# A change to a kernel

A Trainium2 kernel in raw Bass. Each change is traced through the code before it is run; then its result is given, and at the end why.

## The inputs

The reference program's inputs, by name, type and shape:

~~~text
x: float32 [16, 256, 128]
ctx_1024: float32 [16, 64, 128]
itok_BxS2_0_99: int32 [16, 64]
mask_1x1xSxS2_if1: int32 [1, 1, 256, 64]
mask_Bx1xSxS2_ff1: float32 [16, 1, 256, 64]
L0_xattn_Wq: float32 [128, 128]
L0_xattn_Wk: float32 [128, 128]
L0_xattn_Wv: float32 [128, 128]
L0_xattn_Wo: float32 [128, 128]
L0_xattn_bo: float32 [128]
L0_ffn_ln_g: float32 [128]
L0_ffn_ln_b: float32 [128]
L0_ffn_aw1: float32 [128, 512]
L0_ffn_ab1: float32 [512]
L0_ffn_aw2: float32 [512, 128]
L0_ffn_ab2: float32 [128]
L0_ffn_gate_w: float32 [128, 6]
L0_ffn_gate_b: float32 [6]
L0_ffn_ew1: float32 [6, 128, 256]
L0_ffn_eb1: float32 [6, 256]
L0_ffn_ew2: float32 [6, 256, 128]
L0_ffn_eb2: float32 [6, 128]
L0_ffn_gens: float32 [4, 128, 128]
L0_ffn_gc_w: float32 [256, 1]
L0_ffn_gc_b: float32 [1]
L1_xattn_Wq: float32 [128, 128]
L1_xattn_bq: float32 [128]
L1_xattn_Wk: float32 [128, 128]
L1_xattn_bk: float32 [128]
L1_xattn_Wv: float32 [128, 128]
L1_xattn_bv: float32 [128]
L1_xattn_Wo: float32 [128, 128]
L1_xattn_bo: float32 [128]
L1_ffn_Wg: float32 [128, 16]
L1_ffn_W1: float32 [16, 128, 256]
L1_ffn_b1: float32 [16, 256]
L1_ffn_W2: float32 [16, 256, 128]
L1_ffn_b2: float32 [16, 128]
L2_xattn_wq: float32 [128, 128]
L2_xattn_bq: float32 [128]
L2_xattn_wk: float32 [128, 128]
L2_xattn_bk: float32 [128]
L2_xattn_wv: float32 [128, 128]
L2_xattn_bv: float32 [128]
L2_xattn_wo: float32 [128, 128]
L2_xattn_bo: float32 [128]
L2_ffn_q_node_w: float32 [15, 128]
L2_ffn_q_node_b: float32 [15]
L2_ffn_q_w1: float32 [16, 128, 64]
L2_ffn_q_b1: float32 [16, 64]
L2_ffn_q_w2: float32 [16, 64, 128]
L2_ffn_q_b2: float32 [16, 128]
L2_ffn_k_node_w: float32 [15, 128]
L2_ffn_k_node_b: float32 [15]
L2_ffn_k_w1: float32 [16, 128, 64]
L2_ffn_k_b1: float32 [16, 64]
L2_ffn_k_w2: float32 [16, 64, 128]
L2_ffn_k_b2: float32 [16, 128]
L2_ffn_v_node_w: float32 [15, 128]
L2_ffn_v_node_b: float32 [15]
L2_ffn_v_w1: float32 [16, 128, 64]
L2_ffn_v_b1: float32 [16, 64]
L2_ffn_v_w2: float32 [16, 64, 128]
L2_ffn_v_b2: float32 [16, 128]
L3_xattn_Wq: float32 [16, 128, 8]
L3_xattn_bq: float32 [16, 8]
L3_xattn_Wk: float32 [16, 128, 8]
L3_xattn_bk: float32 [16, 8]
L3_xattn_Wv: float32 [16, 128, 8]
L3_xattn_bv: float32 [16, 8]
L3_xattn_Wo: float32 [128, 128]
L3_xattn_bo: float32 [128]
L3_ffn_weight_int8: int8 [128, 128]
L3_ffn_weight_scale: float32 [128, 1]
L3_ffn_bias: float32 [128]
~~~

## The kernel

This version passes the check below. Parts that the changes do not touch are left out, as marked.

~~~python
from contextlib import ExitStack
import concourse.bass as bass
from concourse import mybir
F32 = mybir.dt.float32
F32R = mybir.dt.float32r
BF16 = mybir.dt.bfloat16
I32 = mybir.dt.int32
I8 = mybir.dt.int8
ALU = mybir.AluOpType
ACT = mybir.ActivationFunctionType
AX = mybir.AxisListType
P = 128
B, S, SK = 16, 256, 64
T = B * S // P
TB = S // P
# ... lines 16 to 20 left out
EPS = 1e-5
NEG = -1e9
def need(eng, sem, value):
    if not isinstance(value, int) or value > 0:
        eng.wait_ge(sem, value)
def need_apart(eng, sem, value, tick):
    if not isinstance(value, int) or value > 0:
        eng.wait_ge(sem, value)
        eng.sem_inc(tick, 1)
class Chain:
    def __init__(self, eng, sem):
        self.eng, self.sem, self.n = eng, sem, 0
    def __call__(self, ins, base=0):
# ... lines 34 to 37 left out
    lo, hi, rows = layout[name]
# ... lines 39 to 41 left out
        self.nc, self.ctx, self.A, self.lay = nc, ctx, A, layouts
        self.X = self.sb("X", [P, T, P])
        self.MV = self.sb("MV", [P, T, 2])
        self.RS = self.sb("RS", [P, T])
        self.RR = self.sb("RR", [P, T])
        self.pack = {}
    def sb(self, name, shape, dt=F32):
        return self.ctx.enter_context(self.nc.sbuf_tensor(name, shape, dt))
    def gpsimd_dma_sem(self, name):
        return self.ctx.enter_context(self.nc.semaphore(name))
    def w(self, pack, name):
        lo, hi, rows = self.lay[pack][name]
        return self.pack[pack][0:rows, lo:hi]
class Stage:
    def __init__(self, core, name):
        self.core, self.name, self.nc = core, name, core.nc
# ... lines 58 to 64 left out
    def sb(self, name, shape, dt=F32):
        return self.stack.enter_context(self.nc.sbuf_tensor(f"{self.name}_{name}", shape, dt))
    def ps(self, name, shape, dt=F32):
        return self.stack.enter_context(self.nc.psum_tensor(f"{self.name}_{name}", shape, dt))
# ... lines 69 to 83 left out
def token_scales(core, st, var, out, tag, at=slice(0, T)):
    ve = st.sb(f"ve{tag}", [P, T])
    sd = st.sb(f"sd{tag}", [P, T])
    nt = st.sb(f"nt{tag}", [P, T])
    s_ve, s_sd, s_own = st.sem(f"ve{tag}"), st.sem(f"sd{tag}"), st.sem(f"rs{tag}")
    def on_scalar(act):
        act.wait_ge(s_ve, 1)
        act.activation(sd[:, at], ve[:, at], ACT.Sqrt).then_inc(s_sd, 1)
    def on_vector(dve):
        dve.tensor_scalar(ve[:, at], var[:, at], EPS, None, ALU.add).then_inc(s_ve, 1)
        dve.wait_ge(s_sd, 1)
        link = Chain(dve, s_own)
        link(dve.reciprocal(out[:, at], sd[:, at]))
        link(dve.tensor_tensor(nt[:, at], ve[:, at], out[:, at], ALU.mult))
        link(dve.tensor_tensor(nt[:, at], nt[:, at], out[:, at], ALU.mult))
        link(dve.tensor_scalar(nt[:, at], nt[:, at], -0.5, 1.5, ALU.mult, ALU.add))
        link(dve.tensor_tensor(out[:, at], out[:, at], nt[:, at], ALU.mult))
    return on_scalar, on_vector
DONE = T - 4
READY, LATE = slice(0, DONE), slice(DONE, T)
def stack_rows(key_mask):
    first = 3 * HR + (3 if key_mask else 0)
# ... lines 106 to 108 left out
def prep_parts(core, L, key_mask, st, pk, pv, between=None):
    KS, VB = core.KS[L], core.VB[L]
# ... lines 111 to 114 left out
    last = stack_rows(key_mask)[1]
    def on_tensor(pe):
        if key_mask:
            pe.wait_ge(s_c, 1)
        for n in range(2):
            ctx = kc[:, 8 * n:8 * n + 8, :] if key_mask else c2[:, 8 * n:8 * n + 8, 0, :]
            for g in range(NQ):
                need(pe, s_l, NQ * n + g - 1)
                pe.matmul(pk[g % 2][0:3 * HR, :], w("wk3")[:, 3 * HR * g:3 * HR * g + 3 * HR], ctx, start=True, stop=True).then_inc(s_k, 1)
        for b in range(B):
            pe.matmul(pv[b // 4][:, P * (b % 4):P * (b % 4) + P], c2[:, b, :, :], w("wv"), start=True, stop=True).then_inc(s_v, 1)
# ... lines 126 to 137 left out
    def on_vector(dve, done=None):
        if key_mask:
            keep = core.keep[:].rearrange("p (b k) -> p b k", k=SK)
            dve.tensor_tensor(kc[:], c2[:, :, 0, :], keep, ALU.mult).then_inc(s_c, 1)
        else:
            dve.wait_ge(s_z, 1)
        if key_mask:
            dve.tensor_scalar(KS[3 * HR:3 * HR + 3, :, :], core.itok[3 * HR:3 * HR + 3, :].unsqueeze(1).to_broadcast([3, NQ, B * SK]), 0.0,
                              core.w("mha0", "neg3")[3 * HR:3 * HR + 3, :], ALU.is_equal, ALU.mult)
        lo = slice(HR, 2 * HR)
        for n in range(2):
            for g in range(NQ):
                dve.wait_ge(s_kt, NQ * n + g + 1)
                kl = KS[lo, g, 512 * n:512 * n + 512]
                dve.scalar_tensor_tensor(kl, pk[g % 2][lo, :], w("bk3")[lo, g:g + 1], kl, ALU.add, ALU.subtract).then_inc(s_l, 1)
                if between is not None:
                    between(dve, NQ * n + g)
        if key_mask:
            for n in range(2, 4):
                dve.wait_ge(s_v, 4 * n + 4)
                for h in range(2):
                    q = slice(64 * h, 64 * h + 64)
                    dve.tensor_copy(VB[q, 4 * n:4 * n + 4, :, h * HD:h * HD + HD], values_of(pv[n], q, h))
            return
        bv = w("bv").rearrange("p (c h d) -> p c h d", h=2, d=HD)
        for h in range(2):
            q = slice(64 * h, 64 * h + 64)
            for n in range(4):
                dve.wait_ge(s_v, 4 * n + 4)
                src = values_of(pv[n], q, h)
                dst = VB[q, 4 * n:4 * n + 4, :, h * HD:h * HD + HD]
                for bb in range(4):
                    ins = dve.tensor_tensor(dst[:, bb], src[:, bb], bv[q, :, h, :], ALU.add)
        ins.then_inc(done, 1)
# ... lines 172 to 181 left out
def prep_mha(core, L, key_mask, statistics=False):
    with Stage(core, f"prep{L}") as st:
        pk = [st.ps(f"pk{n}", [P, 512])[:] for n in range(2)]
# ... lines 185 to 187 left out
            bn, s_bn = st.sb("bn", [P, GT * NG // 2, 6]), st.sem("bn")
# ... lines 189 to 199 left out
        on_tensor, on_scalar, on_vector, _ = prep_parts(core, L, key_mask, st, pk, pv, between)
# ... lines 201 to 220 left out
    sb = lambda name, shape, dt=F32: stack.enter_context(core.nc.sbuf_tensor(f"{name}{L}", shape, dt))
    mask.keep, mask.any_word = mask.raw if mask.raw.dtype == F32 else sb("keep", [P, n, SK]), sb("any_word", [1, 1], I32)
def mask_parts(core, L, mask, st, pm):
    lo, lor = st.sb(f"lo{L}", [P, P]), st.sb(f"lor{L}", [1, 1])
    s_m, s_t, s_own = st.sem(f"mask_m{L}"), st.sem(f"mask_t{L}"), st.sem(f"mask_own{L}")
    def on_tensor(pe):
        pe.wait_ge(s_m, 1)
        pe.transpose(pm, lo[:], core.w("ctx", "ident")).then_inc(s_t, 1)
    def on_vector(dve):
        link = Chain(dve, s_own)
        dve.memset(lo[:], 1.0)
        link(dve.tensor_scalar(mask.keep[:], mask.raw[:], 0.0, None, ALU.not_equal))
        dve.tensor_reduce(lo[:, 0:1], mask.keep[:], AX.XY, ALU.min).then_inc(s_m, 1)
        dve.wait_ge(s_t, 1)
        link(dve.tensor_reduce(lor[:], pm[0:1, :], AX.X, ALU.min))
        dve.tensor_scalar(mask.any_word[:], lor[:], -1.0, 1.0, ALU.mult, ALU.add)
# ... lines 237 to 245 left out
        self.core = core
# ... lines 247 to 259 left out
        self.half = lambda t, h: t[:, W * h:W * h + W]
# ... lines 261 to 310 left out
        act.activation(out, self.gens, ACT.Copy, scale=2.0 ** -SQUARINGS / (TAYLOR - k)).then_inc(self.s_part, 1)
    def on_vector(self, dve, link, k):
        half, E, ET = self.half, self.E, self.ET
# ... lines 314 to 354 left out
def mha(core, L, mask=None, key_mask=False, gather=False):
    X, MV, RS = core.X, core.MV, core.RS
    KS, VB = core.KS[L], core.VB[L]
    ident = core.w("ctx", "ident")
# ... lines 359 to 363 left out
    QB, KB, QT = 3, 4, 4
    QS = QT * P
    SC = HD ** -0.5
    with Stage(core, f"mha{L}") as st:
        two = lambda name, shape, dt=F32: [st.sb(f"{name}{u}", shape, dt) for u in range(2)]
        xh = st.sb("xh", [P, QT, P])
# ... lines 370 to 372 left out
        nm = st.sb("nm", [P, T, H])
        nx = two("nx", [P, TB, NQ, 2, NH], F32R)
        nT = two("nT", [2 * H, S], F32R)
        PT = [core.XH[:, 16 * u:16 * u + 16, :].rearrange("p (c t) d -> p c (t d)", c=CH) for u in range(2)]
        OT = two("OT", [P, 2, S])
        if key_mask:
            xT, at, aT = st.sb("xT", [P, QS]), st.sb("at", [P, P]), two("aT", [P, P])
# ... lines 380 to 383 left out
        rc, bn = two("rc", [P, CH, 2]), two("bn", [P, 6])
        NB = st.sb("NB", [P, T])
        ve, sd, nt = (st.sb(n, [P, T]) for n in ("ve", "sd", "nt"))
# ... lines 387 to 414 left out
        LD, LM, LW = 16 * 3, 16, 16 * 2
# ... lines 416 to 425 left out
        live = lambda t: 0 <= t < T
# ... lines 427 to 700 left out
        def _(dve):
# ... lines 702 to 715 left out
                    dve.tensor_reduce(nm[:, t, :], pS[:], AX.X, ALU.max, negate=True).then_inc(s["nm"], 1)
# ... lines 717 to 755 left out
                        dve.tensor_tensor(X[:, x, :], pY, X[:, x, :], ALU.add).then_inc(s["X"], 1)
# ... lines 757 to 772 left out
                        dve.tensor_scalar(ve[:, READY], MV[:, READY, 1], EPS, None, ALU.add).then_inc(s["ve"], 1)
# ... lines 774 to 778 left out
                            dve.tensor_scalar(ve[:, READY], NB[:, READY], EPS, None, ALU.add).then_inc(s["ve"], 1)
# ... lines 780 to 810 left out
            def scales(k):
                lo, hi = groups[k]
                at = slice(QT * lo, QT * hi)
                dve.tensor_scalar(ve[:, at], MV[:, at, 1], EPS, None, ALU.add).then_inc(s["ve"], 1)
                dve.wait_ge(s["sd"], k + 1)
                rs_link(dve.reciprocal(RS[:, at], sd[:, at]))
                rs_link(dve.tensor_tensor(nt[:, at], ve[:, at], RS[:, at], ALU.mult))
                rs_link(dve.tensor_tensor(nt[:, at], nt[:, at], RS[:, at], ALU.mult))
                rs_link(dve.tensor_scalar(nt[:, at], nt[:, at], -0.5, 1.5, ALU.mult, ALU.add))
                rs_link(dve.tensor_tensor(RS[:, at], RS[:, at], nt[:, at], ALU.mult))
                dve.scalar_tensor_tensor(NB[:, at], MV[:, at, 0], -1.0, RS[:, at], ALU.mult, ALU.mult).then_inc(s["nb"], 1)
# ... lines 822 to 833 left out
            else:
                flag = dve.alloc_register(f"masked{L}")
                dve.reg_load(flag, mask.any_word[0:1, 0:1])
                with dve.If_eq(flag, 0):
                    dve.sem_inc(s["G"], TB * B)
# ... lines 839 to 850 stand in the diff
        fn(b, b % 2)
def live(b):
    return not isinstance(b, int) or 0 <= b < B
MARK = -3e38
def prep_top(core):
    w = lambda n: core.w("top", n)
    with Stage(core, "ptop") as st:
        VT = st.sb("VT", [P, B, 2, SK])
        pk, pv, pw = st.ps("pk", [P, 2, 512]), st.ps("pv", [P, 2, 512]), st.ps("pw", [P, 4, 4, P])
# ... lines 860 to 885 left out
def attention_top(core):
    X, MV, RS = core.X, core.MV, core.RS
    ident = core.w("ctx", "ident")
    w = lambda n: core.w("top", n)
    TOP, R8 = 32, 8
    with Stage(core, "top") as st:
        two = lambda name, shape: [st.sb(f"{name}{u}", shape) for u in range(2)]
        xh, xT, qT = two("xh", [P, TB, P]), two("xT", [P, S]), two("qT", [P, S])
        sc, wk, pr = (two(n, [P, TB, SK]) for n in ("sc", "wk", "pr"))
        pk = two("pk", [P, TB, P])
        PT = two("PT", [P, S])
# ... lines 897 to 910 stand in the diff
        def _(pe):
            def x_transposes(b, u):
                need(pe, s["xh"], b + 1)
# ... lines 914 to 916 left out
                ins.then_inc(s["xTp"], 1)
# ... lines 918 to 927 left out
            def slot(b, u):
                if live(b - 1):
                    need(pe, s["pk"], b)
                    need(pe, s["PT"], b - 1)
                    for j in range(TB):
                        ins = pe.transpose(pT[:, P * j:P * j + P], pk[1 - u][:, j, :], ident)
                    ins.then_inc(s["PTp"], 1)
                if live(b - 1):
                    need(pe, s["PT"], b)
                    need(pe, s["X"], b - 1)
                    for j in range(TB):
                        ins = pe.matmul(pY[:, P * j:P * j + P], PT[1 - u][:, P * j:P * j + P], core.VWo[:, b - 1, :], start=True, stop=True)
                    ins.then_inc(s["Y"], 1)
                if live(b + 2):
# ... lines 942 to 952 stand in the diff
                need(act, s["xTp"], b - 1)
                for j in range(TB):
                    t = TB * b + j
                    ins = act.activation(xh[u][:, j, :], X[:, t, :], ACT.Identity, bias=NB[:, bass.ds(t, 1)], scale=RS[:, bass.ds(t, 1)])
                ins.then_inc(s["xh"], 1)
            def x_evac(b, u):
                need(act, s["xTp"], b + 1)
                need(act, s["qp"], b - 1)
                act.activation(xT[u][:], pQ[:, 0:S], ACT.Copy).then_inc(s["xT"], 1)
            def q_evac(b, u):
# ... lines 963 to 968 stand in the diff
                    need(act, s["Y"], b - 2)
                    act.activation(PT[1 - u][:], pT[:, 0:S], ACT.Copy).then_inc(s["PT"], 1)
                if live(b):
                    need(act, s["nm"], b + 1)
                    need(act, s["pk"], b - 1)
                    for j in range(TB):
                        ins = act.activation(pr[u][:, j, :], sc[u][:, j, :], ACT.Exp, bias=nm[u][:, j:j + 1])
                    ins.then_inc(s["P"], 1)
# ... lines 977 to 982 stand in the diff
            act.wait_ge(s["nb"], 1)
            normalise(0, 0)
            normalise(1, 1)
            for b in range(2):
# ... lines 987 to 1009 stand in the diff
            def scaled(b, u):
                need(dve, s["S"], b + 1)
                need(dve, s["P"], b - 1)
                dve.tensor_scalar(sc[u][:], pS[u][:, 0:TB * SK].rearrange("p (t k) -> p t k", t=TB), float(P) ** -0.5, None,
                                  ALU.mult).then_inc(s["sc"], 1)
# ... lines 1015 to 1024 left out
                    dve.tensor_scalar(nm[u][:], m8[u][:, :, 0, 0], -1.0, None, ALU.mult).then_inc(s["nm"], 1)
# ... lines 1026 to 1037 left out
            def final(b, u, step):
# ... lines 1039 to 1046 left out
                if step == 1:
                    need_apart(dve, s["X"], b + 1, s["tick"])
                    for j in range(TB):
# ... lines 1050 to 1062 stand in the diff
                for r in range(TOP // R8):
                    if live(b - 2) and r < 2:
                        final(b - 2, u, 2 * r)
                    if live(b):
                        best8(b, u, r)
                    if live(b - 2) and r < 2:
                        final(b - 2, u, 2 * r + 1)
                    if live(b):
                        mark8(b, u, r)
                if live(b):
                    keep(b, u)
            for u in range(2):
# ... lines 1075 to 1081 stand in the diff
def group_slots(eng, fn):
    fn(0, 0)
    fn(1, 1)
    with eng.Fori(1, NG // 2 - 1) as i:
# ... lines 1086 to 1091 left out
def ffn_moe_rotated(core):
    X, MV, RS = core.X, core.MV, core.RS
    ident = core.w("ctx", "ident")
    w = lambda n: core.w("ffn0", n)
    NP = NE + 2
    with Stage(core, "ffn0") as st:
# ... lines 1098 to 1100 left out
        xh = [st.sb(f"xh{u}", [P, GT, P]) for u in range(2)]
        xT = [st.sb(f"xT{u}", [P, GT * P]) for u in range(2)]
# ... lines 1103 to 1109 left out
        lg, oa, ob, pr = (st.sb(n, [P, GT, NE]) for n in ("lg", "oa", "ob", "pr"))
# ... lines 1111 to 1114 left out
        bn = st.sb("bn", [P, GT, 6])
        mv = st.sb("mv", [P, GT, 2])
        pX, pG, pI, pA = (st.ps(n, [P, 512]) for n in ("pX", "pG", "pI", "pA"))
# ... lines 1118 to 1121 left out
        rs_act, rs_dve = token_scales(core, st, MV[:, :, 1], RS[:], "a", LATE)
# ... lines 1123 to 1129 left out
        def _(pe):
# ... lines 1131 to 1136 left out
            def logits(g, u):
                need(pe, s["xT"], g + 1)
                need(pe, s["wT"], g)
                for j in range(GT):
                    ins = pe.matmul(pG[:, NE * j:NE * j + NE], xT[u][:, P * j:P * j + P], w("gate_w"), start=True, stop=True)
                ins.then_inc(s["lg"], 1)
# ... lines 1143 to 1281 left out
            def split(g, u):
                need(dve, s["xT"], g + 1)
                need(dve, s["H"], 2 * NP * (g - 1))
                dve.tensor_copy(xTh[u][:], xT[u][:]).then_inc(s["hi"], 1)
                need(dve, s["hi"], g + 1)
                dve.tensor_tensor(xTl[u][:], xT[u][:], xTh[u][:], ALU.subtract).then_inc(s["xs"], 1)
            def gating(g, u, part):
                n = [(0, 7, 12)[part]]
                def link(ins):
                    n[0] += 1
                    ins.then_inc(s["own"], 1)
                    dve.wait_ge(s["own"], GATE * g + n[0])
# ... lines 1294 to 1398 left out
N1, H1 = 16, 256
CAP = -(-5 * T * P // (4 * N1))
BITS = 28
NXT = N1 * CAP // P
RING, TR, PIECES = 12, 8, 6
SUB = [(0, P), (P, P), (2 * P, CAP - 2 * P)]
def route_top1(core, masks):
    X, MV, RS = core.X, core.MV, core.RS
    nc = core.nc
    ident = core.w("ctx", "ident")
# ... lines 1409 to 1416 stand in the diff
        upto, resume = (st.sb(n, [P, N1, T], BF16) for n in ("upto", "resume"))
        below, one16 = st.sb("below", [P, P], BF16), st.sb("one16", [P, P], BF16)
# ... lines 1419 to 1421 left out
        t1, t2, t3 = (st.sb(n, [SELP, MIXC], BF16) for n in ("t1", "t2", "t3"))
        mx, sm, vv = (st.sb(n, [P, T]) for n in ("mx", "sm", "vv"))
        found = st.sb("found", [P, 4 * T * N1])
        MT, ones, hit = (found[:, T * N1 * n:T * N1 * n + T * N1] for n in range(3))
        in_row = found[:].bitcast(BF16).rearrange("p (t r) -> p t r", r=P)
        half = lambda lo, n: chosen[:, lo:lo + n // 2].bitcast(BF16)
        in_tile = half(0, T * NXT).rearrange("p (t j) -> p t j", j=NXT)
        of_token = half(T * NXT // 2, 2 * T * NXT).rearrange("p (t k j) -> p t k j", k=2, j=NXT)
        count16, row16, tile16 = st.sb("count16", [P, P], BF16), st.sb("row16", [P, T], BF16), st.sb("tile16", [P, T], BF16)
        slot, token = st.sb("slot", [P, T]), st.sb("token", [P, NXT])
        cand, thr, ge = (st.sb(n, [P, 2]) for n in ("cand", "thr", "ge"))
# ... lines 1433 to 1442 stand in the diff
        c2 = core.w("ctx", "ctxT2").rearrange("p (b r k) -> p b r k", r=2, k=SK)
        kw = lambda L, name: core.w(f"mha{L}", name)
        HALVES = 2 * 4 * NQ
        pV = [pL, pX[0], pX[1], pR]
# ... lines 1447 to 1455 left out
        over_tiles = lambda a: a.unsqueeze(2).to_broadcast(EH_T)
        bt = lambda a: a.unsqueeze(2).to_broadcast(SH)
# ... lines 1458 to 1482 stand in the diff
                pe.matmul(pX[i % 2][stacked, 0:2 * P], kw(L, "wk3")[:, 3 * HR * g:3 * HR * g + 3 * HR], c2[:, 4 * n:4 * n + 4, 0, :],
                          start=True, stop=True).then_inc(s["k"], 1)
# ... lines 1485 to 1517 left out
            pe.wait_ge(s["of"], 1)
            for t in range(T):
                if t % TR == 0:
                    pe.wait_ge(s["row"], t // TR + 1)
                ins = pe.matmul(pM[:, 0:2 * NXT], in_row[:, t, :], of_token[:, t, :, :].rearrange("p k j -> p (k j)"), start=(t == 0), stop=(t == T - 1))
            ins.then_inc(s["tok"], 1)
            for q in range(4, 8):
# ... lines 1525 to 1536 stand in the diff
                L, n, g, at = half_keys(i)
                act.wait_ge(s["k"], i + 1)
                act.activation(core.KS[L][stacked, g, at], pX[i % 2][stacked, 0:2 * P], ACT.Identity, bias=kw(L, "bk3")[stacked, g:g + 1]).then_inc(s["kt"], 1)
# ... lines 1540 to 1552 left out
            for i in range(9, HALVES):
# ... lines 1554 to 1556 left out
                if i == HALVES - 12:
                    act.wait_ge(s["t3"], 1)
                    act.wait_ge(s["t2"], 1)
                    act.activation(t1[:], t2[:], ACT.Identity, scale=part(1)).then_inc(s["t1"], 1)
                if i == HALVES - 8:
                    act.wait_ge(s["piece"], 4)
                    act.wait_ge(s["t1"], 2)
                    act.activation(t2[:], raw_mix, ACT.Identity, scale=part(2)).then_inc(s["t2"], 1)
                keys(i)
        @blk.vector
# ... lines 1567 to 1588 stand in the diff
            link(dve.tensor_reduce(sm[:], ex, AX.X, ALU.add))
            link(dve.reciprocal(vv[:], sm[:]))
            link(dve.tensor_tensor(vv[:], vv[:], mx[:], ALU.mult))
            link(dve.tensor_tensor(oh, ex, bt(mx[:]), ALU.is_equal))
# ... lines 1593 to 1595 left out
            dve.tensor_tensor(mv, oh, bt(vv[:]), ALU.mult).then_inc(s["mvp"], 1)
# ... lines 1597 to 1605 left out
                dve.scalar_tensor_tensor(hit, MT, at, ones, op, ALU.mult, accum_out=cnt[:, 0:1]).then_inc(s["cnt"], 1)
# ... lines 1607 to 1614 left out
                dve.tensor_scalar(thr[:, 0:1], thr[:, 0:1], ge[:, 0:1], None, ALU.add).then_inc(s["thr"], 1)
# ... lines 1616 to 1629 left out
            dve.tensor_scalar(dg[:, 0:N1], ident[0:N1, 0:N1], thr[0:N1, 0:1], None, ALU.mult).then_inc(s["own"], 1)
            link.n += 1
            dve.wait_ge(s["own"], link.n)
            dve.tensor_scalar(dg[:, N1:2 * N1], ident[0:N1, 0:N1], ge[0:N1, 0:1], None, ALU.mult).then_inc(s["dgr"], 1)
# ... lines 1634 to 1639 left out
            dve.tensor_tensor(ca, ca, by_expert(oh), ALU.mult).then_inc(s["eqr"], 1)
# ... lines 1641 to 1651 left out
            dve.tensor_tensor(kp, kp, ranked, ALU.add).then_inc(s["eqr"], 1)
# ... lines 1653 to 1670 left out
            dve.tensor_tensor(of_token[:, :, 1, :], in_tile, count16[:, 0:T].unsqueeze(2).to_broadcast(TJ), ALU.mult).then_inc(s["of"], 1)
# ... lines 1672 to 1688 left out
            dve.tensor_copy(token[:], pM[:, 0:NXT]).then_inc(s["tb"], 1)
            dve.wait_ge(s["tb"], 1)
            dve.scalar_tensor_tensor(core.token[:], pM[:, NXT:2 * NXT], float(P), token[:], ALU.mult, ALU.add).then_inc(s["sl"], 1)
# ... lines 1692 to 1694 left out
        def _(sp):
            A = core.A
            for n in range(2):
                lo, hi, _ = core.lay["tree_full"][f"w{n + 1}"]
                sp.dma_start(raw_w[n], A["tree_full"][:, lo:hi]).then_inc(core.trees_loaded, 16)
# ... lines 1700 to 1712 stand in the diff
            pool.memset(one16[:], 1.0)
            pool.tensor_copy(count16[:], w("counts"))
            pool.tensor_scalar(below[:], w("below"), 1.0, None, ALU.subtract).then_inc(s["bw"], 2)
            pool.memset(resume[:], 1.0).then_inc(s["res"], 1)
            pool.wait_ge(s["res"], 1)
            pool.memset(resume[:, :, 0:1], 0.0).then_inc(s["res"], 1)
            pool.wait_ge(s["res"], 2)
            for n, (high, low) in enumerate(halves):
                pool.wait_ge(s["high"], n + 1)
                pool.tensor_tensor(low[:], raw_w[n], high[:], ALU.subtract).then_inc(s["piece"], 1)
            pool.wait_ge(s["t1"], 1)
            pool.tensor_tensor(raw_mix, raw_mix, t1[:], ALU.subtract).then_inc(s["piece"], 1)
            pool.wait_ge(s["piece"], 3)
            for L in range(2):
                last, KS, VB = stack_rows(False)[1], core.KS[LS[L]], core.VB[LS[L]]
# ... lines 1728 to 1731 left out
                for h in range(2):
                    pool.memset(VB[64 * h:64 * h + 64, :, :, 2 * HD + h:2 * HD + h + 1], 1.0).then_inc(s["fill"], 1)
                    pool.wait_ge(s["fill"], 4 * L + 3 + h)
            pool.wait_ge(s["t2"], 1)
            pool.tensor_tensor(raw_mix, raw_mix, t2[:], ALU.subtract).then_inc(s["piece"], 1)
            pool.wait_ge(s["t1"], 2)
            pool.wait_ge(s["t3"], 1)
            pool.tensor_tensor(t3[:], t3[:], t1[:], ALU.add).then_inc(s["piece"], 1)
            pool.wait_ge(s["t2"], 2)
# ... lines 1741 to 1747 stand in the diff
def run_experts(core):
    X, MV = core.X, core.MV
    ident = core.w("ctx", "ident")
    w = lambda n: core.w("route", n)
    W1, W2 = core.EW1, core.EW2
    with Stage(core, "exp") as st:
        two = lambda name, shape: [st.sb(f"{name}{u}", shape) for u in range(2)]
        xT, hid, ye = two("xT", [P, CAP]), two("hid", [P, 2, CAP]), two("ye", [P, 3, P])
        b2 = st.sb("b2", [P, N1 * P])
        pX = [st.ps(f"pX{u}", [P, 512]) for u in range(2)]
# ... lines 1758 to 1775 left out
        def _(pe):
            def turn(e):
                need(pe, s["xT"], e - 1)
                first = CAP * e
                while first < CAP * e + CAP:
                    j, q = divmod(first, P)
                    n, o = min(P - q, CAP * e + CAP - first), first - CAP * e
                    pe.wait_ge(core.ring_in[j % RING], 16 * (j // RING + 1))
                    ins = pe.transpose(pX[e % 2][:, o:o + n], core.ring[j % RING][q:q + n, :], ident[q:q + n, q:q + n])
                    first += n
                ins.then_inc(s["xTp"], 1)
# ... lines 1787 to 1807 left out
        def _(act):
            for e in range(N1):
                for c in range(2):
                    act.wait_ge(s["H"], 2 * e + c + 1)
                    need(act, s["Yp"], e - 1)
                    act.activation(hid[e % 2][:, c, :], pH[2 * (e % 2) + c][:, 0:CAP], ACT.Gelu_apprx_tanh,
                                   bias=w("b1")[:, 2 * e + c:2 * e + c + 1]).then_inc(s["h"], 1)
# ... lines 1815 to 1819 left out
                dve.tensor_copy(xT[e % 2][:], pX[e % 2][:, 0:CAP]).then_inc(s["xT"], 1)
# ... lines 1821 to 1842 left out
NT, LW, NLEAF = 3, 64, 16
NCH = NLEAF * LW // P
SELP = 64
MIXC = NCH * P + P
BIG = 2.0 ** 100
GT_P = GT * P
NJ = T + NLEAF
# ... lines 1850 to 1852 left out
LB, RB = 4, 3
MAGIC = 1.5 * 2.0 ** 23
def tree_buffers(core, stack):
    sb = lambda name, shape, dt: stack.enter_context(core.nc.sbuf_tensor(name, shape, dt))
    core.w1h, core.w2h = sb("w1h", [P, NCH * P], F32R), sb("w2h", [P, NCH * P], F32R)
    core.w1l, core.w2l = sb("w1l", [P, NCH * P], F32R), sb("w2l", [P, NCH * P], F32R)
    core.mix = sb("mix", [SELP, MIXC], BF16)
# ... lines 1860 to 1868 left out
        self.step = {s: m for m, s in enumerate(dense)}
    def sparse(self, s, lag):
        for n, first in enumerate((self.K0, self.V0)):
# ... lines 1872 to 1874 left out
    def batch(self, s, lag=0):
        b = s - self.S0 - lag
        return b if 0 <= b < B else None
def attention_trees(core):
    X, MV, RS, XH = core.X, core.MV, core.RS, core.XH
    ident = core.w("ctx", "ident")
    w = lambda n: core.w("tree", n)
    SC = float(P) ** -0.5
    at = TreeSlots()
    with Stage(core, "tree") as st:
        two = lambda name, shape, dt=F32: [st.sb(f"{name}{u}", shape, dt) for u in range(2)]
        XQ = st.sb("XQ", [P, 2, T * P])
# ... lines 1887 to 1892 left out
        xs = [st.sb(f"xs{v}", [P, GT, P]) for v in range(RB)]
# ... lines 1894 to 1902 left out
        half = lambda a, lo, n: a[:, lo:lo + n // 2].bitcast(BF16)
        r2 = half(xsT[0], 0, NT * 4 * T).rearrange("p (n l t) -> p n l t", n=NT, t=T)
# ... lines 1905 to 1911 left out
        ones, negb = early[:, 3 * P:3 * P + NLEAF], early[:, 3 * P + NLEAF:3 * P + NLEAF + NT * NLEAF]
        row_of, place = st.sb("row_of", [P, T]), st.sb("place", [P, 2, T], I32)
        found, table = early[0:1, P:P + NJ], st.sb("table", [1, 2 * NJ], I32)
        nm, sm, rc = (st.sb(n, [P, T]) for n in ("nm", "sm", "rc"))
# ... lines 1916 to 2022 left out
            def turn(b):
                pe.wait_ge(s["P"], b + 1)
                need(pe, s["PT"], b)
                for j in range(TB):
                    for n in range(TB):
                        c0 = S * j + P * n
                        ins = pe.transpose(pT[:, c0:c0 + P], pr[b % 2][:, c0:c0 + P], ident)
                ins.then_inc(s["PTp"], 1)
# ... lines 2031 to 2100 left out
            def rows(i):
                n, j0 = i // XG, GT * (i % XG)
                if j0 == 0:
                    act.wait_ge(s_sent[n], 16 * T)
                need(act, s["tr"], i - RB + 1)
                act.dma_start(xs[i % RB][:], core.tx[n][P * j0:P * j0 + GT_P, :].rearrange("(t p) d -> p t d", p=P)).then_inc(s_rows[i % RB], 16)
# ... lines 2107 to 2199 left out
            def split(g):
                u = g % 2
                dve.wait_ge(s["xT"], g + 1)
                need(dve, s["H"], NCH * (g - 1))
                xT = XQ[:, 0, cols_of(GT * g, GT)]
                link(dve.tensor_copy(xTh[u][:], xT))
                dve.tensor_tensor(xTl[u][:], xT, xTh[u][:], ALU.subtract).then_inc(s["xs"], 1)
# ... lines 2207 to 2327 left out
def quantised_linear(core):
# ... lines 2329 to 2331 left out
    with Stage(core, "q8") as st:
        two = lambda name, shape, dt=F32: [st.sb(f"{name}{u}", shape, dt) for u in range(2)]
        W8, idb = st.sb("W8", [P, P], BF16), st.sb("idb", [P, P], BF16)
        XQ = st.sb("XQ", [P, T, P], BF16)
# ... lines 2336 to 2351 left out
            def turn(g):
                pe.wait_ge(s["xq"], g + 1)
                if g >= 2:
                    pe.wait_ge(s["qT"], g - 1)
                for j in range(GT):
                    ins = pe.transpose(pT[g % 2][:, P * j:P * j + P], XQ[:, GT * g + j, :], idb[:])
                ins.then_inc(s["qTp"], 1)
# ... lines 2359 to 2429 left out
def place(core, stack, names):
    for name in names:
        width = max(hi for _, hi, _ in core.lay[name].values())
        core.pack[name] = stack.enter_context(core.nc.sbuf_tensor("w_" + name, [P, width], F32))
# ... lines 2434 to 2444 left out
def load(core):
    A = core.A
    KS, VB = core.KS[0], core.VB[0]
    last = stack_rows(True)[1]
# ... lines 2449 to 2469 left out
def four_layers(nc, A, layouts):
    with ExitStack() as ctx:
# ... lines 2472 to 2484 left out
        core.xd = nc.dram_tensor("expert_rows", [T * P, P], F32, kind="Internal").ap()
        core.ring_in = [core.gpsimd_dma_sem(f"expert_tile_in{n}") for n in range(RING)]
        core.qd = nc.dram_tensor("queries", [2, NG, P, GT * P], F32, kind="Internal").ap()
        core.md = nc.dram_tensor("shifts", [B, 2 * H, S], F32, kind="Internal").ap()
# ... lines 2489 to 2494 stand in the diff
            core.KS[L], core.VB[L] = sb(stack, f"KS{L}", [P, NQ, B * SK], F32R), sb(stack, f"VB{L}", [P, B, CH, VW])
        with ExitStack() as layer0:
# ... lines 2497 to 2499 left out
            with ExitStack() as early:
                place(core, early, ["mha0", "rotg", "rot"])
                core.itok = sb(early, "itok", [P, B * SK], I32)
                core.keep = sb(early, "keep", [P, B * SK])
                attention_buffers(0, early)
                load(core)
# ... lines 2506 to 2514 stand in the diff
            core.trees_loaded, core.experts_loaded = (ctx.enter_context(nc.semaphore(n)) for n in ("trees_loaded", "experts_loaded"))
            for L in (2, 3):
                mask_buffers(core, L, masks[L], stack)
            attention_buffers(3, stack)
            with ExitStack() as trees:
                tree_buffers(core, trees)
                with ExitStack() as layer2:
                    attention_buffers(2, layer2)
                    with ExitStack() as experts:
                        core.EW = sb(experts, "EW", [P, 2 * N1 * H1])
                        core.EW1 = core.EW[:, 0:N1 * H1].rearrange("p (e h) -> p e h", h=H1)
                        core.EW2 = core.EW[:, N1 * H1:2 * N1 * H1].rearrange("p (e c d) -> p e c d", e=N1, c=2)
# ... lines 2527 to 2532 stand in the diff
            mha(core, 3, masks[3])
        quantised_linear(core)
def packs(I):
    import numpy as np
    f = lambda a: np.asarray(a, np.float32)
    row = lambda v, n=1: np.tile(np.asarray(v).reshape(1, -1), (P, n))
# ... lines 2539 to 2549 left out
    def heads(first):
        own = (pidx[:, None] % HR // HD == np.arange(NH)[None]).astype(np.float32)
# ... lines 2552 to 2594 left out
    own = np.where(chosen, trees("b1")[0].reshape(1, -1), np.float32(0))
    first = np.concatenate([np.where(chosen, np.float32(BIG), np.float32(0)), np.zeros((NLEAF, P), np.float32)], 1)
# ... lines 2597 to 2648 left out
~~~

## The check

Each version is built for the chip and then run in the instruction-level simulator with its race detector on. The run must end, and the outputs must be finite and agree with the reference within bounds. A version can fail by a data race, a semaphore race, a deadlock, NaN or inf, wrong values, a read of memory that it has not written, or a refusal by the build. The simulator fills memory that was never written with NaN and refuses most reads of bytes that still belong to an earlier tile.

## Change 1, to the kernel above

~~~diff
--- before.py
+++ after.py
@@ -839,12 +839,12 @@
                     pipeline(False)
                 with dve.If_ne(flag, 0):
                     pipeline(True)
-def batch_slots(eng, fn, lag, last=1):
+def batch_slots(eng, fn, lag, last=1, first=2):
     fn(0, 0)
     fn(1, 1)
-    fn(2, 0)
-    fn(3, 1)
-    with eng.Fori(2, B // 2 - last) as i:
+    for b in range(2, 2 * first):
+        fn(b, b % 2)
+    with eng.Fori(first, B // 2 - last) as i:
         fn(2 * i, 0)
         fn(2 * i + 1, 1)
     for b in range(B - 2 * last, B + lag):
@@ -897,14 +897,19 @@
         m8 = two("m8", [P, TB, TOP // R8, R8])
         NB = st.sb("NB", [P, T])
         nm, sm, rc = two("nm", [P, TB]), two("sm", [P, TB]), two("rc", [P, TB])
-        bn, mv = st.sb("bn", [P, TB, 6]), st.sb("mv", [P, TB, 2])
+        bn, mv = st.sb("bn", [P, TB, 6]), two("mv", [P, TB, 2])
         pQ = st.ps("pQ", [P, 512])
         pS = [st.ps(f"pS{u}", [P, 512]) for u in range(2)]
         pT = st.ps("pT", [P, 512])
         pY = st.ps("pY", [P, 512])
-        names = "xh bo xTp xT qp q S sc top nm P pk PTp PT Y X bn own zero tick none nb".split()
+        names = "xh bo xTp xT qp q S sc top nm P pk PTp PT Y X bn own zero tick none nb fin half r2 x2 x2Tp x2T lg tick2".split()
         s = {n: st.sem(n) for n in names}
-        none = st.sb("none", [P, P])
+        none, halves = st.sb("none", [P, P]), st.sb("halves", [P, TB])
+        rs2, nb2 = two("rs2", [P, TB]), two("nb2", [P, TB])
+        ve, nt = st.sb("ve", [P, TB]), st.sb("nt", [P, TB])
+        x2, x2T = two("x2", [P, TB, P]), two("x2T", [P, S])
+        pX2 = st.ps("pX2", [P, 512])
+        pL = core.pL
         rs_act, rs_dve = token_scales(core, st, MV[:, :, 1], RS[:], "a")
         blk = st.block()
         @blk.tensor
@@ -942,11 +947,26 @@
                     x_transposes(b + 2, u)
                     queries(b + 2, u)
                     scores(b + 2, u)
+                if live(b - 4):
+                    logits(b - 4, u)
+                if live(b - 3):
+                    turn(b - 3, 1 - u)
+            def turn(b, u):
+                need(pe, s["x2"], b + 1)
+                need(pe, s["x2T"], b - 1)
+                for j in range(TB):
+                    ins = pe.transpose(pX2[:, S * u + P * j:S * u + P * j + P], x2[u][:, j, :], ident)
+                ins.then_inc(s["x2Tp"], 1)
+            def logits(b, u):
+                need(pe, s["x2T"], b + 1)
+                for j in range(TB):
+                    ins = pe.matmul(pL[:, bass.ds(N1 * (TB * b + j), N1)], x2T[u][:, P * j:P * j + P], core.w("route", "Wg"), start=True, stop=True)
+                ins.then_inc(s["lg"], 1)
             for b in range(2):
                 x_transposes(b, b)
                 queries(b, b)
                 scores(b, b)
-            batch_slots(pe, slot, 2)
+            batch_slots(pe, slot, 5, first=3)
         @blk.scalar
         def _(act):
             def normalise(b, u):
@@ -963,6 +983,18 @@
                 need(act, s["qp"], b + 1)
                 need(act, s["S"], b - 1)
                 act.activation(qT[u][:], pQ[:, 0:S], ACT.Identity, bias=w("bq")).then_inc(s["q"], 1)
+            def rows(b, u):
+                need(act, s["r2"], b + 1)
+                need(act, s["x2Tp"], b - 1)
+                need(act, core.rows_out[u], 8 * (b - u))
+                for j in range(TB):
+                    t = TB * b + j
+                    ins = act.activation(x2[u][:, j, :], X[:, t, :], ACT.Identity, bias=nb2[u][:, j:j + 1], scale=rs2[u][:, j:j + 1])
+                ins.then_inc(s["x2"], 1)
+            def rows_evac(b, u):
+                need(act, s["x2Tp"], b + 1)
+                need(act, s["lg"], b - 1)
+                act.activation(x2T[u][:], pX2[:, S * u:S * u + S], ACT.Copy).then_inc(s["x2T"], 1)
             def slot(b, u):
                 if live(b - 1):
                     need(act, s["PTp"], b)
@@ -977,6 +1009,10 @@
                 if live(b + 2):
                     x_evac(b + 2, u)
                     q_evac(b + 2, u)
+                if live(b - 4):
+                    rows_evac(b - 4, u)
+                if live(b - 3):
+                    rows(b - 3, 1 - u)
                 if live(b + 3):
                     normalise(b + 3, 1 - u)
             rs_act(act)
@@ -987,23 +1023,50 @@
                 x_evac(b, b)
                 q_evac(b, b)
             normalise(2, 0)
-            batch_slots(act, slot, 2, last=2)
+            batch_slots(act, slot, 5, last=2, first=3)
         @blk.sync
         def _(sp):
             sp.wait_ge(s["none"], 1)
             for q in range(2 * NS // (8 * P)):
                 sorted_rows = core.tx[q % 2].rearrange("(q n p) d -> q p n d", n=8, p=P)
                 sp.dma_start(sorted_rows[q // 2], none[:].unsqueeze(1).to_broadcast([P, 8, P])).then_inc(core.rows_cleared, 16)
+            for b in range(B):
+                sp.wait_ge(s["x2"], b + 1)
+                sp.dma_start(core.xd[S * b:S * b + S, :].rearrange("(t p) d -> p t d", p=P), x2[b % 2][:]).then_inc(core.rows_out[b % 2], 16)
             sp.wait_ge(core.rows_cleared, 16 * (2 * NS // (8 * P)))
+            for u in range(2):
+                sp.wait_ge(core.rows_out[u], 8 * B)
         @blk.gpsimd
         def _(pool):
             pool.memset(none[:], 0.0).then_inc(s["none"], 1)
-            def slot(b):
-                need(pool, s["xh"], b + 1)
-                xs = X[:, bass.ds(TB * b, TB), :]
-                pool.tensor_tensor(xs, xs, w("bo").rearrange("p (t d) -> p t d", t=TB), ALU.add).then_inc(s["bo"], 1)
-            with pool.Fori(0, B) as b:
-                slot(b)
+            pool.memset(halves[:], -0.5).then_inc(s["half"], 1)
+            pool.wait_ge(s["half"], 1)
+            OPS = 7
+            def scales(b, u):
+                n = [0]
+                def link(ins):
+                    n[0] += 1
+                    ins.then_inc(s["half"], 1)
+                    need_apart(pool, s["half"], OPS * b + n[0] + 1, s["tick2"])
+                need(pool, s["x2"], b - 1)
+                need_apart(pool, s["fin"], b + 1, s["tick2"])
+                link(pool.tensor_scalar(ve[:], mv[u][:, :, 1], EPS, None, ALU.add))
+                link(pool.tensor_tensor(rs2[u][:], ve[:], halves[:], ALU.pow))
+                link(pool.tensor_tensor(nt[:], ve[:], rs2[u][:], ALU.mult))
+                link(pool.tensor_tensor(nt[:], nt[:], rs2[u][:], ALU.mult))
+                link(pool.tensor_scalar(nt[:], nt[:], -0.5, 1.5, ALU.mult, ALU.add))
+                link(pool.tensor_tensor(rs2[u][:], rs2[u][:], nt[:], ALU.mult))
+                link(pool.tensor_tensor(nt[:], mv[u][:, :, 0], rs2[u][:], ALU.mult))
+                assert n[0] == OPS
+                pool.tensor_scalar(nb2[u][:], nt[:], -1.0, None, ALU.mult).then_inc(s["r2"], 1)
+            def slot(b, u):
+                if live(b):
+                    need(pool, s["xh"], b + 1)
+                    xs = X[:, bass.ds(TB * b, TB), :]
+                    pool.tensor_tensor(xs, xs, w("bo").rearrange("p (t d) -> p t d", t=TB), ALU.add).then_inc(s["bo"], 1)
+                if live(b - 2):
+                    scales(b - 2, u)
+            batch_slots(pool, slot, 2, first=3)
         @blk.vector
         def _(dve):
             OWN = TB * 2 * (TOP // R8)
@@ -1050,13 +1113,11 @@
                         ins = dve.bn_stats(bn[:, j, :], X[:, TB * b + j, :])
                     ins.then_inc(s["bn"], 1)
                 if step == 2:
-                    need_apart(dve, s["bn"], 2 * b + 1, s["tick"])
+                    need(dve, s["r2"], b - 1)
+                    need_apart(dve, s["bn"], b + 1, s["tick"])
                     for j in range(TB):
-                        ins = dve.bn_aggr(mv[:, j, :], bn[:, j, :])
-                    ins.then_inc(s["bn"], 1)
-                if step == 3:
-                    need(dve, s["bn"], 2 * b + 2)
-                    dve.tensor_scalar(MV[:, bass.ds(TB * b, TB), :], mv[:], 1.0, None, ALU.mult)
+                        ins = dve.bn_aggr(mv[u][:, j, :], bn[:, j, :])
+                    ins.then_inc(s["fin"], 1)
             def slot(b, u):
                 if live(b):
                     scaled(b, u)
@@ -1075,7 +1136,7 @@
                 dve.memset(pk[u][:, :, SK:P], 0.0).then_inc(s["zero"], 1)
             rs_dve(dve)
             dve.scalar_tensor_tensor(NB[:], MV[:, :, 0], -1.0, RS[:], ALU.mult, ALU.mult).then_inc(s["nb"], 1)
-            batch_slots(dve, slot, 2)
+            batch_slots(dve, slot, 2, first=3)
 NROT, NE, EH = 4, 6, 256
 GT = 4
 NG = T // GT
@@ -1409,8 +1470,7 @@
     w = lambda n: core.w("route", n)
     slots = core.slots
     with Stage(core, "route") as st:
-        XH = core.XH
-        xT = [st.sb(f"xT{u}", [P, GT * P]) for u in range(2)]
+        pL = core.pL
         chosen = st.sb("chosen", [P, 4 * T * N1])
         ex, oh, mv = (chosen[:, T * N1 * n:T * N1 * n + T * N1].rearrange("p (t e) -> p t e", e=N1) for n in range(3))
         ca, kp = (st.sb(n, [P, N1, T], BF16)[:] for n in ("ca", "kp"))
@@ -1433,10 +1493,9 @@
         cnt, same = st.sb("cnt", [P, 2], F32R), st.sb("same", [P, P], F32R)
         dg, rows = st.sb("dg", [N1, 2 * N1]), st.sb("rows", [P, 2 * N1])
         pX = [st.ps(f"pX{u}", [P, 512]) for u in range(2)]
-        pL, pM, pC, pP, pR = (st.ps(n, [P, 512]) for n in ("pL", "pM", "pC", "pP", "pR"))
-        names = "xh xTp xT L own cnt tot thr dx ex mvp MTp rowsp dgr eqr ca prf ones sl xd high piece t1 t2 t3 bw mix same res k kt lo fill v vb of row tok tb".split()
+        pM, pC, pP, pR = (st.ps(n, [P, 512]) for n in ("pM", "pC", "pP", "pR"))
+        names = "own cnt tot thr dx ex mvp MTp rowsp dgr eqr ca prf ones sl back high piece t1 t2 t3 bw mix same res k kt lo fill v vb of row tok tb".split()
         s = {n: st.sem(n) for n in names}
-        rs_act, rs_dve = token_scales(core, st, MV[:, :, 1], RS[:], "a")
         mask_prep = [mask_parts(core, L, masks[L], st, pC[:, P * (L - 2):P * (L - 2) + P]) for L in (2, 3)]
         halves = [(w1, w2) for w1, w2 in ((core.w1h, core.w1l), (core.w2h, core.w2l))]
         LS = (2, 3)
@@ -1458,25 +1517,8 @@
         be = lambda a: a.unsqueeze(1).to_broadcast(SH)
         @blk.tensor
         def _(pe):
-            def turn(g):
-                pe.wait_ge(s["xh"], g + 1)
-                if g >= 2:
-                    pe.wait_ge(s["xT"], g - 1)
-                for j in range(GT):
-                    ins = pe.transpose(pX[g % 2][:, P * j:P * j + P], XH[:, GT * g + j, :], ident)
-                ins.then_inc(s["xTp"], 1)
-            turn(0)
-            for g in range(NG):
-                if g + 1 < NG:
-                    turn(g + 1)
-                pe.wait_ge(s["xT"], g + 1)
-                for j in range(GT):
-                    at = (GT * g + j) * N1
-                    ins = pe.matmul(pL[:, at:at + N1], xT[g % 2][:, P * j:P * j + P], w("Wg"), start=True, stop=True)
-                ins.then_inc(s["L"], 1)
-                if g == NG - 2:
-                    for on_tensor, _ in mask_prep:
-                        on_tensor(pe)
+            for on_tensor, _ in mask_prep:
+                on_tensor(pe)
             def keys(i):
                 L, n, g, _ = half_keys(i)
                 need(pe, s["lo"], i - 1)
@@ -1525,12 +1567,6 @@
                 values(q)
         @blk.scalar
         def _(act):
-            rs_act(act)
-            for g in range(NG):
-                act.wait_ge(s["xTp"], g + 1)
-                if g >= 2:
-                    act.wait_ge(s["L"], g - 1)
-                act.activation(xT[g % 2][:], pX[g % 2][:], ACT.Copy).then_inc(s["xT"], 1)
             act.wait_ge(s["dx"], 1)
             act.activation(ex, ex, ACT.Exp).then_inc(s["ex"], 1)
             def keys(i):
@@ -1567,22 +1603,16 @@
         def _(dve):
             link = Chain(dve, s["own"])
             dve.memset(ones, 1.0)
-            rs_dve(dve)
-            for g in range(NG):
-                for t in range(GT * g, GT * g + GT):
-                    ins = dve.tensor_scalar(XH[:, t, :], X[:, t, :], MV[:, t, 0:1], RS[:, t:t + 1], ALU.subtract, ALU.mult)
-                ins.then_inc(s["xh"], 1)
-            for _, on_vector in mask_prep:
-                on_vector(dve)
             def low(i):
                 L, n, g, at = half_keys(i)
                 dve.wait_ge(s["kt"], i + 1)
                 kl = core.KS[L][low_rows, g, at]
                 dve.scalar_tensor_tensor(kl, pX[i % 2][low_rows, 0:2 * P], kw(L, "bk3")[low_rows, g:g + 1], kl, ALU.add, ALU.subtract).then_inc(s["lo"], 1)
-            dve.wait_ge(s["L"], NG)
             L3 = pL[:].rearrange("p (t e) -> p t e", e=N1)
             link(dve.tensor_reduce(mx[:], L3, AX.X, ALU.max))
             dve.tensor_tensor(ex, L3, bt(mx[:]), ALU.subtract).then_inc(s["dx"], 1)
+            for _, on_vector in mask_prep:
+                on_vector(dve)
             low(0)
             dve.wait_ge(s["ex"], 1)
             link(dve.tensor_reduce(mx[:], ex, AX.X, ALU.max))
@@ -1700,13 +1730,13 @@
             mix_lo = core.lay["tree_full"]["mixq"][0]
             sp.dma_start(raw_mix, A["tree_full"][0:SELP, mix_lo:mix_lo + MIXC]).then_inc(s["mix"], 16)
             for g in range(NG):
-                sp.wait_ge(s["xh"], g + 1)
-                sp.dma_start(core.xd[GT * P * g:GT * P * g + GT * P, :].rearrange("(t p) d -> p t d", p=P), XH[:, GT * g:GT * g + GT, :]).then_inc(s["xd"], 16)
+                sp.dma_start(core.XH[:, GT * g:GT * g + GT, :], core.xd[GT * P * g:GT * P * g + GT * P, :].rearrange("(t p) d -> p t d", p=P)).then_inc(s["back"], 16)
             sp.wait_ge(s["piece"], PIECES)
             for e in range(N1):
                 sp.dma_start(core.EW1[:, e, :], A["L1_W1"][e]).then_inc(core.experts_loaded, 16)
                 sp.dma_start(core.EW2[:, e, :, :], A["L1_W2"][e].rearrange("(c h) d -> h c d", c=2)).then_inc(core.experts_loaded, 16)
             sp.wait_ge(core.experts_loaded, 16 * 2 * N1)
+            sp.wait_ge(s["back"], 16 * NG)
         @blk.gpsimd
         def _(pool):
             pool.tensor_copy(same[:], w("same")).then_inc(s["same"], 1)
@@ -1741,7 +1771,8 @@
             pool.wait_ge(s["piece"], PIECES - 1)
             pool.tensor_tensor(core.mix[:], t3[:], t2[:], ALU.add).then_inc(s["piece"], 1)
             pool.wait_ge(s["sl"], 1)
-            pool.wait_ge(s["xd"], 16 * NG)
+            for u in range(2):
+                pool.wait_ge(core.rows_out[u], 8 * B)
             for j in range(RING):
                 pool.indirect_dma_start(core.ring[j][:], None, core.xd[:, :], bass.IndirectOffsetOnAxis(ap=core.token[:, j:j + 1], axis=0),
                                         bounds_check=T * P - 1, oob_is_err=False).then_inc(core.ring_in[j], 16)
@@ -2489,6 +2520,7 @@
         core.ys = nc.dram_tensor("slots_out", [N1 * CAP, P], F32, kind="Internal").ap()
         core.tx = [nc.dram_tensor(f"leaf_rows{n}", [NS, P], F32, kind="Internal").ap() for n in range(2)]
         core.ty = [nc.dram_tensor(f"leaf_results{n}", [NS, P], F32, kind="Internal").ap() for n in range(2)]
+        core.rows_out = [ctx.enter_context(nc.semaphore(f"rows_out{u}")) for u in range(2)]
         core.rows_cleared = ctx.enter_context(nc.semaphore("rows_cleared"))
         sb = lambda stack, name, shape, dt=F32: stack.enter_context(nc.sbuf_tensor(name, shape, dt))
         def attention_buffers(L, stack):
@@ -2506,9 +2538,11 @@
                 prep_mha(core, 0, True, statistics=True)
                 mha(core, 0, key_mask=True)
             ffn_moe_rotated(core)
+        kept = ctx.enter_context(ExitStack())
         with ExitStack() as layer:
             core.KT[1], core.VWo = sb(layer, "KT1", [P, B * SK]), sb(layer, "VWo", [P, B, P])
             prep_top(core)
+            core.pL = kept.enter_context(nc.psum_tensor("logits", [P, T * N1], F32))
             attention_top(core)
         masks = {2: Mask(core.raw2, -1e-9, True), 3: Mask(core.raw3, NEG, False)}
         with ExitStack() as stack:
@@ -2527,6 +2561,7 @@
                         core.token = sb(experts, "token", [P, NXT], I32)
                         core.ring = [sb(experts, f"ring{n}", [P, P]) for n in range(RING)]
                         route_top1(core, masks)
+                        kept.close()
                         run_experts(core)
                     mha(core, 2, masks[2], gather=True)
                 attention_trees(core)
~~~

### Trace

1. Hunks in order.
- `batch_slots` gains `first`; trips 2 to 2*first-1 are peeled.
- `attention_top` buffers: double `mv`; new `halves`, `rs2`, `nb2`, `ve`, `nt`, `x2`, `x2T`; PSUM `pX2` and outer `core.pL`; ten new semaphores.
- PE slot: `logits(b - 4, u)`, then `turn(b - 3, 1 - u)`; lag 5.
- ACT slot: `rows_evac(b - 4, u)`, then `rows(b - 3, 1 - u)`; lag 5, last=2.
- SP: a store of `x2` to `core.xd` per batch on `rows_out[b % 2]`, plus final waits.
- Pool: `scales(b - 2, u)`, seven linked operations and a last one incrementing `r2`.
- DVE: one `bn` increment per batch, aggregation into `mv[u]` with `fin`, and no MV write.
- `route_top1`: turn, logits, scales and normalisation removed; masks moved; XH reloaded from `xd` on `back`.
- `four_layers`: `rows_out`, `kept`, and `kept.close()` before `run_experts`.

2. Loop coverage. With first=3, last=1, trips are 0, 1, 2..5, then i=3..6 giving 6..13, then from 14. ACT with last=2 loops i=3..5, giving 6..11, then 12..20. At b=11, `normalise(14)` is in range; PE at 13 reaches batch 15. The first dynamic ACT trip b=6 runs `rows_evac(2)` with lg>=1 and `rows(3, 1)` with x2Tp>=2 and rows_out[1]>=8*(3-1)=16. Every dynamic value is positive. ACT runs `rows(15)` at b=18 and `rows_evac(15)` at b=19; Pool reaches `scales(15)` at b=17. Nothing is skipped or doubled.

3. PSUM. `pL` is T*N1=32*16=512 fp32, exactly one bank. The top stage has pQ, two pS, pT, pY, pX2 and pL: seven banks. Route has two pX, pM, pC, pP, pR and kept pL, the previous printed count. `pL` is entered after `prep_top` returns and closed after the route stage, so it nests properly.

4. Is `pX2`, one bank for both halves, a collision? The Trainium skill's PSUM page makes a PE write and an ACT read on the same bank and quadrant an error even at disjoint columns. `turn(b)` waits only x2T>=b-1, which covers evacuation of b-2, not b-1. But it also waits `need(pe, s["x2"], b + 1)`, incremented by `rows(b)`. ACT slot b+3 issues `rows_evac(b - 1)` before `rows(b)`, and ACT is strict FIFO on the skill's TensorE page. With b=5: slot 8 runs rows_evac(4), then rows(5); turn(5) therefore follows evac(4). In the other direction, `rows_evac(b)` waits x2Tp>=b+1, and turn(b+1) needs rows(b+1), issued after that evacuation. No overlap remains.

5. Buffer reuse on ACT, PE and SP. `rows(b,u)` overwrites x2[u] after x2Tp>=b-1 (transposes of b-2) and rows_out[u]>=8*(b-u). For b=2 that is 16, one store; for b=15 it is 112, seven stores. Only one store per semaphore is in flight, so the DMA warning about shared counts does not bite. x2T[u] is overwritten after lg>=b-1, meaning logits of b-2. Each pX2 half waits x2T>=b-1. These distances fit two slots.

6. Pool chain. `half` starts at 1 by the memset, and each batch adds 7. For b=0 the waits are 2..8; b=1 waits 9..15, as `OPS * b + n[0] + 1` gives. rs2 and nb2 are overwritten after x2>=b-1, so rows(b-2) has read them. mv[u] is read after fin>=b+1, and DVE overwrites it after r2>=b-1, which follows all of batch b-2's operations. `nt`'s last reader, the nb2 operation, is not linked; batch b+1 rewrites nt at its third operation, after waiting for its own second. Each core handles its own partitions in FIFO order, and nothing here crosses partitions, so the GPSIMD warning is not triggered.

7. Operands on Pool: all fp32 SBUF, shapes [P,2]; no PSUM. Whether `ALU.pow` in a Pool tensor_tensor is accepted is not stated by the Trainium skill. It would give ve^-0.5, and the next four operations apply one Newton step. This remains an unproved, not failing, point.

8. DVE. With the second `bn` increment gone, wait b+1 matches one increment per batch. bn_stats of b+1 follows bn_aggr of b on the same FIFO, and step 1 of b+1 first waits for an X increment issued after that aggregation. Step 3 is now empty. Does anything still need MV? The route readers of MV and RS are removed in the diff; later layers must use statistics of X after the experts change it. The writer is left out, and the token statistics of the old X would have been wrong there too.

9. Deadlock. ACT slot b needs turn(b-4) from PE slot b-1, lg for b-6 from PE slot b-2, and r2 for b-3 from Pool slot b-1. That Pool step needs fin from DVE slot b-1 and Y(b-3) from PE slot b-2. PE slot b's logits(b-4) and turn(b-3) need ACT slot b, but PE has already issued that slot's PTp, Y, x_transposes and queries, all ACT needs first. Pool slot b needs rows(b-4) from ACT slot b-1. DVE slot b needs scales(b-4) from Pool slot b-2. Every edge goes backward or to an earlier part of the same slot.

10. Is "route" Wg loaded by then? attention_top's SP block is fully printed and loads no pack; no `place` is printed between it and route_top1, whose Pool starts on `w("same")` unwaited. The load therefore predates the stage, though its line is left out.

11. Route order. DVE reads pL, increments dx, then runs the masks; PE begins with `on_tensor`, waiting on s_m, incremented by a DVE operation after those pL reads. So the later write through `pV[0]`, which is pL, cannot precede them. DVE waits s_t from PE, which needs only s_m: no cycle. For the shared pC, the second mask's s_m comes after the first mask's linked read, so its transpose does not collide. ACT's keys and `low(0)` then run as before.

12. xd and XH. SP waits both rows_out at 8*B=128, eight stores of 16, before the top stage ends; Pool in route waits the same totals before gathering. The reload uses the matching `(t p) d -> p t d` layout, and `back` is waited at 16*NG. x*rs2+nb2 equals the old (x-mean)*rs. Removed names xh, xTp, xT, L and xd have no remaining printed use. SBUF grows by little over 4 KiB; the total cannot be formed.

13. Weighing. No printed line yields a race, cycle or stale read. The riskiest new access is pX2's shared bank, closed by `need(pe, s["x2"], b + 1)` together with ACT's order. Residual risk lies in pow on Pool, the dynamic PSUM output, and left-out lines. The forecast is a pass.

Verdict before the run: it passes the check (chance of passing: 80 in 100).

### Result

The version passed the check.

## Why change 1 passed

A near version was refused by the build:

~~~text
AssertionError: a register-held lhsT / LDWEIGHTS address is not supported with float32 operands
  line 968, in _: batch_slots(pe, slot, 5)
  line 848, in batch_slots: fn(2 * i, 0)
  line 952, in slot: turn(b - 3, 1 - u)
  line 957, in turn: ins = pe.transpose(pX2[:, S * u + P * j:S * u + P * j + P], XH[:, TB * b + j, :], ident)
~~~

From that version to this one (the hunks that bear on the fault; 12 others are left out):

~~~diff
--- before.py
+++ after.py
@@ -898,16 +898,17 @@
         NB = st.sb("NB", [P, T])
         nm, sm, rc = two("nm", [P, TB]), two("sm", [P, TB]), two("rc", [P, TB])
-        bn, mv = st.sb("bn", [P, TB, 6]), st.sb("mv", [P, TB, 2])
+        bn, mv = st.sb("bn", [P, TB, 6]), two("mv", [P, TB, 2])
         pQ = st.ps("pQ", [P, 512])
         pS = [st.ps(f"pS{u}", [P, 512]) for u in range(2)]
         pT = st.ps("pT", [P, 512])
         pY = st.ps("pY", [P, 512])
-        names = "xh bo xTp xT qp q S sc top nm P pk PTp PT Y X bn own zero tick none nb fin half r2 x2 x2Tp x2T lg".split()
+        names = "xh bo xTp xT qp q S sc top nm P pk PTp PT Y X bn own zero tick none nb fin half r2 x2 x2Tp x2T lg tick2".split()
         s = {n: st.sem(n) for n in names}
-        none, halves = st.sb("none", [P, P]), st.sb("halves", [P, T])
-        RS2, NB2, ve, nt = (st.sb(n, [P, T]) for n in ("RS2", "NB2", "ve", "nt"))
-        x2T = two("x2T", [P, S])
+        none, halves = st.sb("none", [P, P]), st.sb("halves", [P, TB])
+        rs2, nb2 = two("rs2", [P, TB]), two("nb2", [P, TB])
+        ve, nt = st.sb("ve", [P, TB]), st.sb("nt", [P, TB])
+        x2, x2T = two("x2", [P, TB, P]), two("x2T", [P, S])
         pX2 = st.ps("pX2", [P, 512])
-        XH, pL = core.XH, core.pL
+        pL = core.pL
         rs_act, rs_dve = token_scales(core, st, MV[:, :, 1], RS[:], "a")
         blk = st.block()
@@ -955,5 +956,5 @@
                 need(pe, s["x2T"], b - 1)
                 for j in range(TB):
-                    ins = pe.transpose(pX2[:, S * u + P * j:S * u + P * j + P], XH[:, TB * b + j, :], ident)
+                    ins = pe.transpose(pX2[:, S * u + P * j:S * u + P * j + P], x2[u][:, j, :], ident)
                 ins.then_inc(s["x2Tp"], 1)
             def logits(b, u):
@@ -985,7 +986,9 @@
             def rows(b, u):
                 need(act, s["r2"], b + 1)
+                need(act, s["x2Tp"], b - 1)
+                need(act, core.rows_out[u], 8 * (b - u))
                 for j in range(TB):
                     t = TB * b + j
-                    ins = act.activation(XH[:, t, :], X[:, t, :], ACT.Identity, bias=NB2[:, bass.ds(t, 1)], scale=RS2[:, bass.ds(t, 1)])
+                    ins = act.activation(x2[u][:, j, :], X[:, t, :], ACT.Identity, bias=nb2[u][:, j:j + 1], scale=rs2[u][:, j:j + 1])
                 ins.then_inc(s["x2"], 1)
             def rows_evac(b, u):
@@ -1028,9 +1031,10 @@
                 sorted_rows = core.tx[q % 2].rearrange("(q n p) d -> q p n d", n=8, p=P)
                 sp.dma_start(sorted_rows[q // 2], none[:].unsqueeze(1).to_broadcast([P, 8, P])).then_inc(core.rows_cleared, 16)
-            for g in range(NG):
-                sp.wait_ge(s["x2"], 2 * g + 2)
-                sp.dma_start(core.xd[GT * P * g:GT * P * g + GT * P, :].rearrange("(t p) d -> p t d", p=P), XH[:, GT * g:GT * g + GT, :]).then_inc(core.rows_out, 16)
+            for b in range(B):
+                sp.wait_ge(s["x2"], b + 1)
+                sp.dma_start(core.xd[S * b:S * b + S, :].rearrange("(t p) d -> p t d", p=P), x2[b % 2][:]).then_inc(core.rows_out[b % 2], 16)
             sp.wait_ge(core.rows_cleared, 16 * (2 * NS // (8 * P)))
-            sp.wait_ge(core.rows_out, 16 * NG)
+            for u in range(2):
+                sp.wait_ge(core.rows_out[u], 8 * B)
         @blk.gpsimd
         def _(pool):
~~~

The easiest break was the operand of the new PE transposes. In the near version `turn` used `XH[:, TB * b + j, :]`, and inside the loop reached by `fn(2 * i, 0)` the batch is a register. The Trainium skill's TensorE page gives a transpose as `out = in.T @ identity`, so the data is the stationary operand. The build refused it: "a register-held lhsT / LDWEIGHTS address is not supported with float32 operands". That rule comes from the message.

This version writes `x2[u][:, j, :]`, where `u` and `j` are Python integers, so the address is fixed. `logits` likewise takes `x2T[u]` as its stationary operand; the register stands only in the output `pL[:, bass.ds(...)]`, which the run accepted.

The two-slot `x2` brings a reuse hazard that a whole `XH` did not have. `need(act, s["x2Tp"], b - 1)` holds `rows` until the transposes of batch b-2 are done, and `need(act, core.rows_out[u], 8 * (b - u))` until its store has landed: 16 at b=2, 112 at b=15. Dropping either wait is not run. The near version stopped in the build, so it shows nothing about ordering.

On a chip. No chip run of this version is shown, and a pass in the simulator leaves that open.

The trace in hindsight. The forecast was right. Steps 4, 5 and 9 decided it: the `pX2` order, the reuse of `x2`, and the absence of a cycle all recount correctly. The trace did not test whether the stationary operand of the new transposes has a fixed address, the point on which the near version was refused; step 7 checks operands on Pool only.

Step 1 is false in "ten new semaphores" for `attention_top`: its list gains eight, `fin half r2 x2 x2Tp x2T lg tick2`.

The result settles that `ALU.pow` on Pool and the register-held `pL` output are accepted by the build and simulator. Step 8 (the X increment, the later MV writer) and step 10 (the load of `Wg`) rested on left-out lines.

To carry over. When float32 PE transposes or matmuls move into a register-driven loop, check that the stationary operand (for a transpose, the data) has a build-time address; if a two-slot buffer supplies it, check that its writer waits for every reader, the store included.
